# A change to a kernel

A Trainium2 kernel in raw Bass. Each change is traced through the code before it is run; then its result is given, and at the end why.

## The inputs

From the reference program:

~~~python
kernel_name = 'mk_perceiver_d2_seqx_r8_8bb12e'
~~~

The reference program's inputs, by name, type and shape:

~~~text
x: float32 [2, 128, 256]
ctx_512: float32 [2, 2048, 64]
L0_xattn_Wq: float32 [256, 256]
L0_xattn_Wkv_expand: float32 [512, 64]
L0_xattn_Wout: float32 [256, 256]
L0_attn_W_qkvz: float32 [12288, 256]
L0_attn_W_ba: float32 [64, 256]
L0_attn_conv_w: float32 [8192, 4]
L0_attn_dt_bias: float32 [32]
L0_attn_A_log: float32 [32]
L0_attn_norm_w: float32 [128]
L0_attn_W_out: float32 [256, 4096]
L0_ffn_w1: float32 [1024, 256]
L0_ffn_w2: float32 [256, 1024]
L1_xattn_Wq: float32 [2048, 256]
L1_xattn_w_kc_q: float32 [16, 128, 192]
L1_xattn_w_kc_kv: float32 [16, 128, 64]
L1_xattn_W_qr: float32 [16, 192, 64]
L1_xattn_W_kr: float32 [16, 64, 64]
L1_xattn_Wo: float32 [256, 2048]
L1_attn_W_kv_down: float32 [256, 64]
L1_attn_W_k_nope: float32 [64, 512]
L1_attn_W_k_rope: float32 [64, 256]
L1_attn_W_v: float32 [64, 512]
L1_attn_W_q_down: float32 [256, 192]
L1_attn_W_q_nope: float32 [192, 2048]
L1_attn_W_q_rope: float32 [192, 1024]
L1_attn_W_o: float32 [2048, 256]
L1_ffn_Wg: float32 [8, 256]
L1_ffn_W1: float32 [896, 256]
L1_ffn_W2: float32 [256, 896]
L1_ffn_W3: float32 [896, 256]
L1_ffn_A1: float32 [8, 32, 256]
L1_ffn_B1: float32 [8, 896, 32]
L1_ffn_A2: float32 [8, 32, 896]
L1_ffn_B2: float32 [8, 256, 32]
L1_ffn_A3: float32 [8, 32, 256]
L1_ffn_B3: float32 [8, 896, 32]
~~~

## The kernel

This version passes the check below. Parts that the changes do not touch are left out, as marked.

~~~python
from contextlib import ExitStack
import concourse.bass as bass
from concourse import mybir
F32 = mybir.dt.float32
BF16 = mybir.dt.bfloat16
U32 = mybir.dt.uint32
ALU = mybir.AluOpType
ACT = mybir.ActivationFunctionType
AX = mybir.AxisListType.X
P = 128
B = 2
D = 256
# ... lines 13 to 18 left out
G_QK, G_V, G_HD, TAPS = 16, 32, 128, 4
RATIO = G_V // G_QK
PAIRS = G_QK // 2
LEVELS = 7
# ... lines 23 to 32 left out
C_ID = 0
# ... lines 34 to 36 left out
C_LV = 512
C_LVT = C_LV + LEVELS * P
C_CQ = C_LVT + LEVELS * P
# ... lines 40 to 60 left out
def build(nc, a, upto=6):
# ... lines 62 to 66 left out
    with ctx:
        bk = [ctx.enter_context(nc.psum_tensor(f"bank{i}", [P, 512], F32))[:] for i in range(4)]
        scores = ctx.enter_context(nc.psum_tensor("scores", [P, 4, 512], F32))
        bk += [scores[:, i, :] for i in range(4)]
        X = sb("X", [P, B, D])
# ... lines 72 to 80 left out
        ident = cst[:, C_ID:C_ID + P]
# ... lines 82 to 108 left out
        def ln_tensor(n):
            nc.tensor.wait_ge(s["ln_xn"], B * (n + 1))
            for c in range(DC):
                for b in range(B):
                    last = nc.tensor.transpose(bk[7][:, c * TOK + b * P:c * TOK + (b + 1) * P],
                                               xn[:, b, c * P:(c + 1) * P], ident)
            last.then_inc(s["ln_tr"], 1)
        def ln_scalar(n):
            nc.scalar.wait_ge(s["ln_tr"], turned(n))
            nc.scalar.copy(xnT[:].rearrange("p c t -> p (c t)"), bk[7]).then_inc(s["ln_xT"], 1)
        env.update(ln_vector=ln_vector, ln_gpsimd=ln_gpsimd, ln_tensor=ln_tensor, ln_scalar=ln_scalar, turned=turned)
# ... lines 120 to 127 left out
        def prefetch(sp, stage):
# ... lines 129 to 132 left out
            elif stage == "b":
                env["w_c"]["load"](sp)
                env["w_d"]["load"](sp)
            elif stage in "de":
# ... lines 137 to 169 left out
def stage_a(nc, a, env, own):
    X, xnT, bk, ident, cst, s = (env[k] for k in ("X", "xnT", "bk", "ident", "cst", "s"))
# ... lines 172 to 187 left out
    S = sb("S", [P, B, 4, 4, P])
# ... lines 189 to 195 left out
    sc_mm, sc_masked, nmax_done, exp_done, tr_mm, tr_cp = (sem(n) for n in "sc_mm sc_masked nmax_done exp_done tr_mm tr_cp".split())
    rec_done, pv_mm, o_cp, ot_mm, ot_cp, y_mm = (sem(n) for n in "rec_done pv_mm o_cp ot_mm ot_cp y_mm".split())
    with nc.Block() as block:
# ... lines 199 to 215 left out
        def _(pe):
# ... lines 217 to 245 left out
            for b in range(B):
                for j in range(4):
                    n = 4 * b + j
                    pe.wait_ge(exp_done, n + 1)
                    for m in range(HG):
                        last = pe.transpose(bk[n][:, m * P:(m + 1) * P], S[:, b, j, m, :], ident)
                    last.then_inc(tr_mm, 1)
# ... lines 253 to 260 left out
            for c in range(DC):
                for b in range(B):
                    last = pe.transpose(bk[1][:, c * TOK + b * P:c * TOK + (b + 1) * P], o[:, b, c * P:(c + 1) * P], ident)
# ... lines 264 to 269 left out
            last.then_inc(y_mm, 1)
        @block.scalar
        def _(act):
            env["ln_scalar"](0)
            for n in range(4):
                act.wait_ge(kq_mm, n + 1)
                dst = (kT if n < 2 else qT)[:, 2 * (n % 2):2 * (n % 2) + 2, :].rearrange("p m t -> p (m t)")
                act.copy(dst, bk[1 + n]).then_inc(kq_cp, 1)
# ... lines 278 to 285 left out
            act.copy(oT[:].rearrange("p c t -> p (c t)"), bk[1]).then_inc(ot_cp, 1)
        @block.vector
        def _(dve):
# ... lines 289 to 300 left out
            for b in range(B):
                for j in range(4):
                    n = 4 * b + j
                    dve.wait_ge(tr_mm, n + 1)
# ... lines 305 to 307 left out
                dve.wait_ge(pv_mm, b + 1)
                dve.tensor_tensor(o[:, b, :].rearrange("p (m j e) -> p m j e", m=4, j=4),
                                  bk[4 * b][:, 0:D].rearrange("p (m j e) -> p m j e", m=4, j=4),
                                  rec[:, b].rearrange("p j m -> p m j").unsqueeze(3).to_broadcast([P, 4, 4, A_HD]),
                                  ALU.mult).then_inc(o_cp, 1)
            dve.wait_ge(y_mm, 1)
            link(dve.tensor_tensor(X[:].rearrange("p b d -> p (b d)"), X[:].rearrange("p b d -> p (b d)"), bk[2], ALU.add))
def early_b(a, sb, sem):
    w = dict(
        slab=[sb(f"b_slab{x}", [P, SLAB]) for x in range(2)], wz=[sb(f"b_wz{x}", [P, DC, 2 * P]) for x in range(2)],
        wo=[sb(f"b_wo{x}", [P, RATIO, D]) for x in range(2)], wba=sb("b_wba", [P, DC, 2 * G_V]),
        dtb=sb("b_dtb", [P, G_V]), alog=sb("b_alog", [P, G_V]), normw=sb("b_normw", [P, 1]),
        w_in=sem("b_w_in"), small_in=sem("b_small_in"), slab_in=[sem(f"b_slab_in{x}") for x in range(2)],
        wz_in=[sem(f"b_wz_in{x}") for x in range(2)], wo_in=[sem(f"b_wo_in{x}") for x in range(2)])
    def load(sp):
        sp.dma_start(w["wba"][:], a["b_wba"]).then_inc(w["w_in"], 16)
        sp.dma_start(w["dtb"][:], a["b_dt"].to_broadcast([P, G_V])).then_inc(w["small_in"], 16)
        sp.dma_start(w["alog"][:], a["b_alog"].to_broadcast([P, G_V])).then_inc(w["small_in"], 16)
        sp.dma_start(w["normw"][:], a["b_norm"]).then_inc(w["small_in"], 16)
        for x in range(2):
            sp.dma_start(w["slab"][x][:], a["b_slab"][x]).then_inc(w["slab_in"][x], 16)
            sp.dma_start(w["wz"][x][:].rearrange("p c n -> p (c n)"), a["b_wz"][x]).then_inc(w["wz_in"][x], 16)
            sp.dma_start(w["wo"][x][:].rearrange("p r n -> p (r n)"), a["b_wo"][x]).then_inc(w["wo_in"][x], 16)
    w["load"] = load
    return w
def stage_b(nc, a, env, own):
    X, xnT, bk, ident, cst, s, mhalf, ones = (env[k] for k in ("X", "xnT", "bk", "ident", "cst", "s", "mhalf", "ones"))
    vlink, plink, alink = env["dve_link"], env["pool_link"], env["act_link"]
    INV = G_HD ** -0.5
# ... lines 337 to 342 stand in the diff
        return [sb(f"{name}{x}", shape) for x in range(2)]
    def sem(name):
        env["used"].append(own.enter_context(nc.semaphore("b_" + name)))
        return env["used"][-1]
    w = env["w_b"]
    slab, wz, wo, wba, dtb, alog, normw = w["slab"], w["wz"], w["wo"], w["wba"], w["dtb"], w["alog"], w["normw"]
    w_in, small_in, slab_in, wz_in, wo_in = w["w_in"], w["small_in"], w["slab_in"], w["wz_in"], w["wo_in"]
    DT = sb("DT", [P, G_QK, 4 * P])
    beta = sb("beta", [P, G_QK, B, RATIO])
    gl = sb("gl", [P, G_QK, B, RATIO])
    t1, t2, t3 = sb("t1", [P, B, G_V]), sb("t2", [P, B, G_V]), sb("t3", [P, B, G_V])
    Gm = [sb(f"Gm{k}", [P, 4, P]) for k in range(4)]
    cpad = two("cpad", [P, 4, B, TAPS - 1 + P])
    yc, qkv = two("yc", [P, 4, B, P]), two("qkv", [P, 4, B, P])
    ssq, square = sb("ssq", [P, 2, 2, B]), two("square", [P, 4, P])
    Np, At, T, TT, Ys = two("Np", [P, 4, P]), two("At", [P, 4, P]), two("T", [P, 4, P]), two("TT", [P, 4, P]), two("Ys", [P, 4, P])
    Vh, vn, sz, hs = two("Vh", [P, 4, P]), two("vn", [P, 4, P]), two("sz", [P, 4, P]), two("hs", [P, 4, P])
    hT = two("hT", [P, 4, P])
    I4 = sb("I4", [P, 4, P])
    carrier = sb("carrier", [P, 2 * LEVELS])
    m8, r8 = sb("m8", [P, 2, 2, B]), sb("r8", [P, 2, 2, B])
    r2, vi = sb("r2", [P, 2, B]), sb("vi", [P, 2, B])
    rqs, rq2 = sb("rqs", [P, 2, B]), sb("rq2", [P, 2, B])
    nb = sb("nb", [P, 2, B, RATIO])
    so, hv, hr, hsc = two("so", [P, 4]), two("hv", [P, 4]), two("hr", [P, 4]), two("hsc", [P, 4])
    (i4_set, ba_mm, ba_act, ba_dve, gl_done, gm_done, dec_mm, dec_exp, dec_done, proj_mm, pads_set, pads_cp, conv_step,
     silu_done, sq_done, kk_mm, vt_mm, z_mm, qk_mm, sz_done, vh_done, norm_var, norm_pow, norm_done, np_done, at_done,
     mt_mm, t_reset, t_upd, tt_last, y_mm, y_cp, tr_mm, tt_cp, zz_mm, zt_mm, tv_mm, vn_done, o_mm, so_done, h_var, h_pow, h_done,
     ht_mm, ht_cp, yp_mm, x_acc) = (sem(n) for n in (
        "i4_set ba_mm ba_act ba_dve gl_done gm_done dec_mm dec_exp dec_done proj_mm pads_set pads_cp conv_step "
        "silu_done sq_done kk_mm vt_mm z_mm qk_mm sz_done vh_done norm_var norm_pow norm_done np_done at_done "
        "mt_mm t_reset t_upd tt_last y_mm y_cp tr_mm tt_cp zz_mm zt_mm tv_mm vn_done o_mm so_done h_var h_pow h_done "
        "ht_mm ht_cp yp_mm x_acc").split())
    PJ, PZ, PY, YZ, ZT = [bk[0], bk[1]], bk[2], bk[3], [bk[4], bk[6]], [bk[5], bk[7]]
    UP4 = cst[:, C_UP:C_UP + P].unsqueeze(1).to_broadcast([P, 4, P])
    def quad(ap):
        return ap.rearrange("p (u k) -> p u k", u=4)
    def mask(base, level):
        m = cst[:, base + level * P:base + (level + 1) * P].bitcast(U32)
        return m.unsqueeze(1).to_broadcast([P, 4, P])
# ... lines 383 to 387 left out
    with nc.Block() as block:
# ... lines 389 to 407 left out
            with sp.Fori(1, PAIRS - 1) as i:
                next_slabs(i)
                next_wz(i, 0)
                next_wo(i)
                next_wz(i, 1)
            next_wo(PAIRS - 1)
        @block.gpsimd
        def _(pool):
            for x in range(2):
                pool.memset(cpad[x][:], 0.0).then_inc(pads_set, 1)
            pool.wait_ge(s["cst_in"], 16)
            for u in range(4):
                pool.tensor_copy(I4[:, u, :], ident).then_inc(i4_set, 1)
            env["ln_gpsimd"](1)
            pool.wait_ge(i4_set, 4)
            for x in range(2):
                pool.tensor_copy(T[x][:], I4[:]).then_inc(t_reset, 1)
            def causal(i, x):
                pool.wait_ge(dec_exp, 2 * i + x + 1)
                t = DT[:, bass.ds(2 * i + x, 1), :].rearrange("p g (u k) -> p (g u) k", u=4)
                pool.tensor_tensor(t, t, UP4, ALU.mult).then_inc(dec_done, 1)
            with pool.Fori(0, PAIRS) as i:
                for x in range(2):
                    causal(i, x)
            def norm(i):
                pool.wait_ge(norm_var, i + 1)
                pool.tensor_tensor(r8[:].rearrange("p x q b -> p (x q b)"), m8[:].rearrange("p x q b -> p (x q b)"),
                                   mhalf[:, 0:8], ALU.pow).then_inc(norm_pow, 1)
            norm(0)
            def body(i, more):
                if more:
                    for x in range(2):
                        pool.wait_ge(tr_mm, 12 * i + 2 * LAST - 1 + x)
                        pool.tensor_tensor(T[x][:], I4[:], I4[:], ALU.mult).then_inc(t_reset, 1)
                    norm(i + 1)
                for x in range(2):
                    pool.wait_ge(h_var, 2 * i + x + 1)
                    pool.tensor_tensor(hr[x][:], hv[x][:], mhalf[:, 0:4], ALU.pow).then_inc(h_pow, 1)
            loop(pool, body)
        @block.tensor
        def _(pe):
            env["ln_tensor"](1)
            pe.wait_ge(w_in, 16)
            pe.wait_ge(s["ln_xT"], env["turned"](1))
            for b in range(B):
                for c in range(DC):
                    last = pe.matmul(bk[0][:, b * HB:(b + 1) * HB], xnT[:, c, b * P:(b + 1) * P], wba[:, c, :],
                                     start=(c == 0), stop=(c == DC - 1))
            last.then_inc(ba_mm, 1)
            def decays(f):
                for k in range(4):
                    pe.wait_ge(gm_done, 4 * f + k + 1)
                    if not isinstance(f, int):
                        pe.wait_ge(dec_exp, 4 * f + k - 3)
                    pe.matmul(bk[4 + k], cst[:, C_LOW:C_LOW + P], Gm[k][:].rearrange("p u k -> p (u k)"),
                              start=True, stop=True).then_inc(dec_mm, 1)
            def project(i, x, chunks=range(4)):
                if 0 in chunks:
                    pe.wait_ge(slab_in[x], 16 * i + 16)
                    if x or not isinstance(i, int) or i > 0:
                        pe.wait_ge(pads_cp, 2 * i + x)
                for ch in chunks:
                    for c in range(DC):
                        last = pe.matmul(PJ[ch // 2][:, ch % 2 * TOK:(ch % 2 + 1) * TOK],
                                         slab[x][:, (c * 4 + ch) * P:(c * 4 + ch + 1) * P], xnT[:, c, :],
# ... lines 473 to 486 stand in the diff
                                     qkv[x][:, 1, b, :], qkv[x][:, 0:2, b, :], start=True, stop=True)
                last.then_inc(kk_mm, 1)
            def gate(i, x):
                pe.wait_ge(wz_in[x], 16 * i + 16)
                if x:
                    pe.wait_ge(vh_done, 2 * i + 2)
                else:
                    pe.wait_ge(sq_done, i + 1)
                for b in range(B):
                    for c in range(DC):
                        last = pe.matmul(PZ[:, b * 2 * P:(b + 1) * 2 * P], xnT[:, c, b * P:(b + 1) * P], wz[x][:, c, :],
                                         start=(c == 0), stop=(c == DC - 1))
                last.then_inc(z_mm, 1)
            def values(i, x):
                if x:
                    pe.wait_ge(vh_done, 2 * i + 1)
                else:
                    pe.wait_ge(sz_done, 2 * i + 1)
                for b in range(B):
                    for r in range(RATIO):
                        u = b * RATIO + r
                        last = pe.transpose(PZ[:, u * P:(u + 1) * P], qkv[x][:, 2 + r, b, :], ident)
                last.then_inc(vt_mm, 1)
            def turn_m(i):
                for x in range(2):
                    pe.wait_ge(np_done, 2 * i + x + 1)
                    for u in range(4):
                        last = pe.transpose(YZ[x][:, u * P:(u + 1) * P], Np[x][:, u, :], ident)
                    last.then_inc(mt_mm, 1)
            def turn_h(i):
                for x in range(2):
                    pe.wait_ge(h_done, 2 * i + x + 1)
                    for u in range(4):
                        last = pe.transpose(ZT[x][:, u * P:(u + 1) * P], hs[x][:, u, :], ident)
                    last.then_inc(ht_mm, 1)
            def y_out(i):
                pe.wait_ge(ht_cp, 2 * i + 2)
                for x in range(2):
                    pe.wait_ge(wo_in[x], 16 * i + 16)
                for b in range(B):
                    for x in range(2):
                        for r in range(RATIO):
                            last = pe.matmul(PY[:, b * D:(b + 1) * D], hT[x][:, b * RATIO + r, :], wo[x][:, r, :],
                                             start=(x + r == 0), stop=(x + r == 2))
                last.then_inc(yp_mm, 1)
            pe.wait_ge(ba_dve, 1)
            project(0, 0)
            decays(0)
# ... lines 535 to 541 stand in the diff
            turn_m(0)
            def body(i, more):
# ... lines 544 to 556 stand in the diff
                    if lv == 1:
                        level_y(0)
                        level_y(1)
                        if more:
                            pe.wait_ge(at_done, 2 * i + 2)
                            project(i + 1, 0, (0, 1))
                        if again:
                            turn_h(i - 1)
                        if more:
                            project(i + 1, 0, (2, 3))
# ... lines 567 to 576 stand in the diff
                        project(i + 1, 1)
                    if lv == 4 and again:
                        y_out(i - 1)
                    if lv == 5:
                        gate(i, 1)
# ... lines 582 to 600 stand in the diff
                        last = pe.matmul(YZ[x][:, u * P:(u + 1) * P], TT[x][:, u, :], Vh[x][:, u, :], start=True, stop=True)
                    last.then_inc(tv_mm, 1)
                if more:
                    pe.wait_ge(pads_cp, 2 * i + 4)
                    for x in range(2):
                        key_products(i + 1, x)
                for x in range(2):
                    pe.wait_ge(vn_done, 2 * i + x + 1)
                    for u in range(4):
                        last = pe.matmul(ZT[x][:, u * P:(u + 1) * P], At[x][:, u, :], vn[x][:, u, :], start=True, stop=True)
                    last.then_inc(o_mm, 1)
                if more:
                    turn_m(i + 1)
            loop(pe, body)
            turn_h(PAIRS - 1)
            pe.wait_ge(x_acc, PAIRS - 1)
            y_out(PAIRS - 1)
        @block.scalar
        def _(act):
            env["ln_scalar"](1)
            act.wait_ge(small_in, 48)
            act.activation(alog[:], alog[:], ACT.Exp).then_inc(ba_act, 1)
            act.wait_ge(ba_mm, 1)
            act.activation(t1[:], bk[0][:, 0:B * HB].rearrange("p (b n) -> p b n", b=B)[:, :, 0:G_V], ACT.Exp, scale=-1.0).then_inc(ba_act, 1)
            act.wait_ge(ba_dve, 1)
            alink(act.activation(t3[:], t2[:], ACT.Abs))
            alink(act.activation(t3[:], t3[:], ACT.Exp, scale=-1.0))
            act.activation(t3[:], t3[:], ACT.Ln, bias=1.0).then_inc(ba_act, 1)
            def pads(i, x):
                act.wait_ge(proj_mm, 2 * i + x + 1)
                for k in range(2):
                    last = act.copy(cpad[x][:, 2 * k:2 * k + 2, :, TAPS - 1:].rearrange("p c b t -> p (c b) t"),
                                    PJ[k].rearrange("p (c t) -> p c t", t=P))
                last.then_inc(pads_cp, 1)
            def silu(i, x):
                act.wait_ge(conv_step, 32 * i + 16 * x + 16)
                act.activation(qkv[x][:].rearrange("p c b t -> p (c b t)"), yc[x][:].rearrange("p c b t -> p (c b t)"),
                               ACT.Silu).then_inc(silu_done, 1)
            def squares(i):
                for x in range(2):
                    act.wait_ge(qk_mm, 2 * i + x + 1)
                    for q in range(2):
                        for b in range(B):
                            n = 2 * q + b
                            last = act.activation(square[x][:, n, :], [PZ, PY][x][:, n * P:(n + 1) * P], ACT.Square,
                                                  accum_out=ssq[:, x, q, b:b + 1])
                last.then_inc(sq_done, 1)
            def gates(i, x):
                act.wait_ge(z_mm, 2 * i + x + 1)
                act.activation(sz[x][:].rearrange("p u k -> p (u k)"), PZ, ACT.Silu).then_inc(sz_done, 1)
            def values(i, x):
                if x == 0:
                    act.wait_ge(norm_done, i + 1)
                act.wait_ge(vt_mm, 2 * i + x + 1)
                for b in range(B):
                    last = act.activation(Vh[x][:, b * RATIO:(b + 1) * RATIO, :],
                                          quad(PZ)[:, b * RATIO:(b + 1) * RATIO, :], ACT.Copy, scale=vi[:, x, b:b + 1])
                last.then_inc(vh_done, 1)
            def turn_h(i):
                for x in range(2):
                    act.wait_ge(ht_mm, 2 * i + x + 1)
                    act.activation(hT[x][:], quad(ZT[x]), ACT.Copy, scale=normw[:, 0:1]).then_inc(ht_cp, 1)
            act.wait_ge(pads_set, 2)
            def decays(f):
                for k in range(4):
                    act.wait_ge(dec_mm, 4 * f + k + 1)
                    act.activation(DT[:, bass.ds(4 * f + k, 1), :].rearrange("p g k -> p (g k)"), bk[4 + k], ACT.Exp).then_inc(dec_exp, 1)
            pads(0, 0)
            decays(0)
            pads(0, 1)
            with act.Fori(1, G_QK // 4) as f:
                decays(f)
            silu(0, 0)
            silu(0, 1)
            squares(0)
            def body(i, more):
                again = not isinstance(i, int) or i > 0
# ... lines 678 to 684 stand in the diff
                    if lv == 1:
                        level_y(0)
                        level_y(1)
                        if again:
                            turn_h(i - 1)
# ... lines 690 to 707 stand in the diff
                    act.wait_ge(o_mm, 2 * i + x + 1)
                    for u in range(4):
                        last = act.activation(Ys[x][:, u, :], quad(ZT[x])[:, u, :], ACT.Square, accum_out=so[x][:, u:u + 1])
                    last.then_inc(so_done, 1)
            loop(act, body)
            turn_h(PAIRS - 1)
        @block.vector
        def _(dve):
            env["ln_vector"](1)
            dve.wait_ge(ba_act, 1)
            vlink(dve.tensor_scalar(alog[:], alog[:], -1.0, None, ALU.mult))
            dve.wait_ge(ba_act, 2)
            ba = bk[0][:, 0:B * HB].rearrange("p (b n) -> p b n", b=B)
            dve.tensor_tensor(t2[:], ba[:, :, G_V:HB], dtb[:].unsqueeze(1).to_broadcast([P, B, G_V]), ALU.add).then_inc(ba_dve, 1)
            vlink(dve.tensor_scalar(t1[:], t1[:], 1.0, None, ALU.add))
            vlink(dve.reciprocal(t1[:], t1[:]))
            for b in range(B):
                vlink(dve.tensor_scalar(beta[:, :, b, :], t1[:, b, :].rearrange("p (g r) -> p g r", r=RATIO), -INV * INV, None, ALU.mult))
            dve.wait_ge(ba_act, 3)
            vlink(dve.scalar_tensor_tensor(t3[:], t2[:], 0.0, t3[:], ALU.max, ALU.add))
            for b in range(B):
                dve.tensor_tensor(gl[:, :, b, :], t3[:, b, :].rearrange("p (g r) -> p g r", r=RATIO),
                                  alog[:].rearrange("p (g r) -> p g r", r=RATIO), ALU.mult).then_inc(gl_done, 1)
            dve.wait_ge(gl_done, 2)
            flat = gl[:].rearrange("p g b r -> p (g b r)")
            def decays(f):
                for k in range(4):
                    if not isinstance(f, int):
                        dve.wait_ge(dec_mm, 4 * f + k - 3)
                    dve.tensor_tensor(Gm[k][:], UP4, flat[:, bass.ds(16 * f + 4 * k, 4)].unsqueeze(2).to_broadcast([P, 4, P]),
                                      ALU.mult).then_inc(gm_done, 1)
            def conv(i, x, taps=range(TAPS)):
                if 0 in taps:
                    dve.wait_ge(pads_cp, 2 * i + x + 1)
                for n in taps:
                    for ch in range(4):
                        w = slab[x][:, DC * 4 * P + ch * TAPS + n:DC * 4 * P + ch * TAPS + n + 1]
                        src = cpad[x][:, ch, :, n:n + P]
                        if n == 0:
                            last = dve.tensor_scalar(yc[x][:, ch], src, w, None, ALU.mult)
                        else:
                            dve.wait_ge(conv_step, 32 * i + 16 * x + 4 * n + ch - 3)
                            last = dve.scalar_tensor_tensor(yc[x][:, ch], src, w, yc[x][:, ch], ALU.mult, ALU.add)
                        last.then_inc(conv_step, 1)
            decays(0)
            conv(0, 0)
            with dve.Fori(1, G_QK // 4) as f:
                decays(f)
            conv(0, 1)
            def wait_masks(signal, count, cell):
                dve.wait_ge(signal, count)
                dve.memset(carrier[:, cell:cell + 1], 0.0)
# ... lines 760 to 771 left out
            def keys(i):
                for x in range(2):
                    dve.wait_ge(kk_mm, 2 * i + x + 1)
                    dt = DT[:, bass.ds(2 * i + x, 1), :].rearrange("p g k -> p (g k)")
                    for b in range(B):
                        for r in range(RATIO):
                            u = b * RATIO + r
                            last = dve.scalar_tensor_tensor(Np[x][:, u, :], PJ[x][:, (2 * b + 1) * P:(2 * b + 2) * P], nb[:, x, b, r:r + 1],
                                                            dt[:, u * P:(u + 1) * P], ALU.mult, ALU.mult)
                    last.then_inc(np_done, 1)
            def attention(i):
                for x in range(2):
                    dt = DT[:, bass.ds(2 * i + x, 1), :].rearrange("p g (u k) -> p (g u) k", u=4)
                    for b in range(B):
                        last = dve.tensor_tensor(At[x][:, b * RATIO:(b + 1) * RATIO, :],
                                                 PJ[x][:, 2 * b * P:(2 * b + 1) * P].unsqueeze(1).to_broadcast([P, RATIO, P]),
                                                 dt[:, b * RATIO:(b + 1) * RATIO, :], ALU.mult)
                    last.then_inc(at_done, 1)
            def first_level(i):
                for x in range(2):
                    dve.wait_ge(t_reset, 2 * i + x + 1)
                    wait_masks(mt_mm, 2 * i + x + 1, x)
                    dve.copy_predicated(T[x][:], mask(C_LV, 0), quad(YZ[x])).then_inc(t_upd, 1)
            def add_y(i):
                dve.wait_ge(yp_mm, i + 1)
                dve.tensor_tensor(X[:].rearrange("p b d -> p (b d)"), X[:].rearrange("p b d -> p (b d)"), PY, ALU.add).then_inc(x_acc, 1)
            mean_squares(0)
            norm(0)
            norm_q(0)
            dve.wait_ge(dec_done, 2 * PAIRS)
            keys(0)
            first_level(0)
            attention(0)
            def body(i, more):
                again = not isinstance(i, int) or i > 0
                for lv in range(1, LEVELS):
                    for x in range(2):
                        if lv < LAST:
# ... lines 810 to 821 stand in the diff
                    dve.wait_ge(tv_mm, 2 * i + x + 1)
                    dve.tensor_tensor(vn[x][:], quad(YZ[x]), nb[:, x].rearrange("p b r -> p (b r)").unsqueeze(2).to_broadcast([P, 4, P]),
                                      ALU.mult).then_inc(vn_done, 1)
                if more:
                    norm(i + 1)
                    keys(i + 1)
                for x in range(2):
                    dve.wait_ge(so_done, 2 * i + x + 1)
                    vlink(dve.tensor_tensor(hv[x][:].rearrange("p (b r) -> p b r", b=B), so[x][:].rearrange("p (b r) -> p b r", b=B),
                                            rq2[:, x, :].unsqueeze(2).to_broadcast([P, B, RATIO]), ALU.mult))
                    dve.tensor_scalar(hv[x][:], hv[x][:], EPS, None, ALU.add).then_inc(h_var, 1)
                if more:
                    first_level(i + 1)
                    attention(i + 1)
                for x in range(2):
                    dve.wait_ge(h_pow, 2 * i + x + 1)
                    vlink(dve.tensor_tensor(hsc[x][:].rearrange("p (b r) -> p b r", b=B), hr[x][:].rearrange("p (b r) -> p b r", b=B),
                                            rqs[:, x, :].unsqueeze(2).to_broadcast([P, B, RATIO]), ALU.mult))
                    for u in range(4):
                        last = dve.scalar_tensor_tensor(hs[x][:, u, :], quad(ZT[x])[:, u, :], hsc[x][:, u:u + 1], sz[x][:, u, :],
                                                        ALU.mult, ALU.mult)
                    last.then_inc(h_done, 1)
                if more:
                    norm_q(i + 1)
            PER = 8
            body(0, True)
            with dve.Fori(1, PAIRS - 1) as i:
                vlink.enter(i, 1, PER)
                body(i, True)
                vlink.leave(PAIRS - 2)
# ... lines 852 to 860 left out
def stage_c(nc, a, env, own):
# ... lines 862 to 879 left out
    xq_done, tr_mm, tr_cp, h_mm, h_done, f_done, y_mm, idb = (sem(n) for n in "xq_done tr_mm tr_cp h_mm h_done f_done y_mm idb".split())
    with nc.Block() as block:
# ... lines 882 to 890 left out
        def _(act):
# ... lines 892 to 897 left out
            act.wait_ge(tr_mm, 1)
            act.copy(xqT[:, 0:DC, :].rearrange("p c t -> p (c t)"), bk[0].bitcast(BF16)[:, 0:DC * TOK]).then_inc(tr_cp, 1)
# ... lines 900 to 907 left out
            for n in range(2):
                act.wait_ge(tr_mm, 2 + n)
                act.copy(xqT[:, 4 * n:4 * n + 4, :].rearrange("p c t -> p (c t)"), bk[n].bitcast(BF16)).then_inc(tr_cp, 1)
        @block.tensor
        def _(pe):
# ... lines 913 to 920 left out
            last.then_inc(tr_mm, 1)
# ... lines 922 to 930 left out
            for n in range(2):
# ... lines 932 to 935 left out
                last.then_inc(tr_mm, 1)
# ... lines 937 to 942 left out
            last.then_inc(y_mm, 1)
        @block.vector
        def _(dve):
# ... lines 946 to 972 left out
            dve.wait_ge(y_mm, 1)
# ... lines 974 to 996 left out
    w.update(load=load, rotate_latents=rotate_latents)
    return w
def stage_d(nc, a, env, own):
    X, xnT, bk, ident, cst, s, scores = (env[k] for k in ("X", "xnT", "bk", "ident", "cst", "s", "scores"))
# ... lines 1001 to 1022 left out
    (kvt_mm, kvt_cp, f1_mm, f1_cp, f2_mm, rope_done, f3_mm, q_done, sc_mm, max_done, exp_done, rc_done, tr_mm,
     tr_act, tr_dve, pv_mm, ev_done, wkv_zero) = (sem(n) for n in (
         "kvt_mm kvt_cp f1_mm f1_cp f2_mm rope_done f3_mm q_done sc_mm max_done exp_done rc_done tr_mm "
# ... lines 1026 to 1032 left out
    with nc.Block() as block:
# ... lines 1034 to 1050 left out
        def _(pe):
            pe.wait_ge(env["w_d"]["kv_done"], 1)
            for g in range(KG):
                for j in range(4):
                    last = pe.transpose(scores[:, g, j * P:(j + 1) * P], KV[:, 4 * g + j].rearrange("p b d -> p (b d)"), ident)
# ... lines 1056 to 1081 left out
            def turn(m, b, g):
                if g >= 2:
                    pe.wait_ge(tr_act, 2 * m + g - 1)
                elif not (isinstance(m, int) and m == 0):
                    pe.wait_ge(tr_dve, 2 * m + g - 1)
                for j in range(4):
                    at = (4 * g + j) * P
                    last = pe.transpose(TP[g % 2][:, j * P:(j + 1) * P], Pr[b][:, at:at + P], ident)
                last.then_inc(tr_mm, 1)
# ... lines 1091 to 1101 left out
            def body(p, first, last_pair):
                for x in range(2):
                    for b in range(B):
                        n = 4 * p + 2 * x + b
                        nxt = (p, 1) if x == 0 else (p + 1, 0)
                        more = not (last_pair and x == 1)
# ... lines 1108 to 1120 left out
                        if more and b == 0:
                            front1(*nxt)
                        if more and b == 1:
# ... lines 1124 to 1126 left out
                        if more and b == 0:
# ... lines 1128 to 1134 left out
        def _(act):
            for g in range(KG):
                act.wait_ge(kvt_mm, g + 1)
                act.copy(KVT[:, g * 512:(g + 1) * 512], scores[:, g, :]).then_inc(kvt_cp, 1)
            env["ln_scalar"](3)
            def front1(p, x):
                act.wait_ge(f1_mm, 2 * p + x + 1)
                act.copy(qh[:], FB[:, 0:TOK])
                act.copy(wc[:].rearrange("p f d -> p (f d)"), FB[0:XQ, TOK:2 * TOK]).then_inc(f1_cp, 1)
            def front3(p, x):
                act.wait_ge(f3_mm, 2 * p + x + 1)
                act.copy(qp[x][0:LAT, :], FB[0:LAT, 0:P])
                act.copy(qp[x][LAT:P, :], FB[LAT:P, P:TOK]).then_inc(q_done, 1)
            def keep(m, h, b):
                act.wait_ge(rc_done, m + 1)
                act.wait_ge(pv_mm, m + 1)
                at = slice(h * LAT, (h + 1) * LAT) if isinstance(h, int) else bass.ds(h * LAT, LAT)
                act.activation(ctxc[:, b, at], CT[:, 0:LAT], ACT.Copy, scale=rc[:, b:b + 1]).then_inc(ev_done, 1)
            def turn(m):
                for g in range(2):
                    act.wait_ge(tr_mm, 4 * m + g + 1)
                    act.copy(Pt[g][:].rearrange("p j q -> p (j q)"), TP[g]).then_inc(tr_act, 1)
            front1(0, 0)
            front3(0, 0)
            def body(p, first, last_pair):
                for x in range(2):
                    for b in range(B):
                        n = 4 * p + 2 * x + b
                        nxt = (p, 1) if x == 0 else (p + 1, 0)
                        more = not (last_pair and x == 1)
                        if not (first and x == 0 and b == 0):
                            turn(n - 1)
                        if more:
# ... lines 1168 to 1177 left out
        def _(dve):
# ... lines 1179 to 1189 left out
            def turn(m):
                for g in range(2, KG):
                    dve.wait_ge(tr_mm, 4 * m + g + 1)
# ... lines 1193 to 1221 left out
    ct_mm, ct_cp, cl_mm, cl_cp, y_mm = (sem(n) for n in "ct_mm ct_cp cl_mm cl_cp y_mm".split())
    with nc.Block() as block:
        @block.tensor
        def _(pe):
            pe.wait_ge(tail_in, 48)
            for q in range(HP + 2):
                if q < HP:
                    if q >= 2:
                        pe.wait_ge(ct_cp, q - 1)
                    for b in range(B):
                        last = pe.transpose(bk[q % 2][:, b * P:(b + 1) * P], ctxc[:, b, q * P:(q + 1) * P], ident)
# ... lines 1233 to 1241 left out
                if q >= 2:
# ... lines 1243 to 1248 left out
                    last.then_inc(y_mm, 1)
        @block.scalar
        def _(act):
            for k in range(HP):
# ... lines 1253 to 1255 left out
                act.copy(ccT[k % 2][:], bk[k % 2][:, 0:TOK]).then_inc(ct_cp, 1)
        @block.vector
        def _(dve):
            for k in range(HP):
                dve.wait_ge(cl_mm, k + 1)
                if k >= 2:
                    dve.wait_ge(y_mm, k - 1)
                dve.tensor_copy(cl[k % 2][:].rearrange("p h t -> p (h t)"), bk[2 + k % 2]).then_inc(cl_cp, 1)
            dve.wait_ge(y_mm, HP)
# ... lines 1265 to 1291 left out
def stage_e(nc, a, env, own):
    X, xnT, bk, ident, cst, s = (env[k] for k in ("X", "xnT", "bk", "ident", "cst", "s"))
# ... lines 1294 to 1311 left out
    S, PT, oT = (two(n, [P, E_REP, P]) for n in ("S", "PT", "oT"))
    nmax, sums, rec = (two(n, [P, E_REP]) for n in ("nmax", "sums", "rec"))
    (kz, c_mm, c_cp, v_mm, v_cp, kn_mm, kr_mm, qn_mm, qr_mm, kn_cp, kr_cp, qn_cp, qr_cp, sc_mm, masked, nmax_done, exp_done,
     rec_done, norm_done, tr_mm, tr_cp, pv_mm, pv_cp, y_mm, x_acc) = (sem(n) for n in (
         "kz c_mm c_cp v_mm v_cp kn_mm kr_mm qn_mm qr_mm kn_cp kr_cp qn_cp qr_cp sc_mm masked nmax_done exp_done "
         "rec_done norm_done tr_mm tr_cp pv_mm pv_cp y_mm x_acc").split())
    KN, KR, QN, QR, SC = bk[0], bk[1], [bk[2], bk[3]], [bk[4], bk[5]], [bk[6], bk[7]]
    scale = (E_NOPE + E_ROPE) ** -0.5
    with nc.Block() as block:
# ... lines 1321 to 1330 left out
        def _(pe):
# ... lines 1332 to 1344 left out
            def project(n):
# ... lines 1346 to 1363 left out
                for k in range(NP):
                    if n:
                        pe.wait_ge(qr_cp, NP * (n - 1) + k + 1)
                        pe.wait_ge(x_acc, n - 1)
# ... lines 1368 to 1374 left out
            for n in range(E_KV):
# ... lines 1376 to 1392 left out
                for b in range(B):
                    pe.wait_ge(norm_done, B * n + b + 1)
                    for j in range(E_REP):
                        last = pe.transpose(SC[b][:, j * P:(j + 1) * P], S[b][:, j, :], ident)
                    last.then_inc(tr_mm, 1)
# ... lines 1398 to 1407 left out
                last.then_inc(y_mm, 1)
        @block.scalar
        def _(act):
            env["ln_scalar"](4)
            act.wait_ge(c_mm, 1)
            act.copy(kvcT[:], KN[0:LAT, 0:TOK]).then_inc(c_cp, 1)
            act.copy(qcT[:].rearrange("p c t -> p (c t)"), KR[0:QH, :]).then_inc(c_cp, 1)
            for b in range(B):
                act.wait_ge(v_mm, b + 1)
                act.copy(v[:, b, :], SC[b]).then_inc(v_cp, 1)
            def copies(n):
# ... lines 1419 to 1422 left out
                act.copy(knT[x][:], KN[:, 0:TOK]).then_inc(kn_cp, 1)
                for k in range(NP):
                    act.wait_ge(qn_mm, NP * n + k + 1)
                    act.copy(qnT[x][:, 2 * k:2 * k + 2, :].rearrange("p h t -> p (h t)"), QN[k]).then_inc(qn_cp, 1)
            copies(0)
            for n in range(E_KV):
# ... lines 1429 to 1436 left out
                for b in range(B):
                    act.wait_ge(pv_mm, B * n + b + 1)
                    if n:
                        act.wait_ge(y_mm, n)
                    act.copy(oT[b][:].rearrange("p j q -> p (j q)"), SC[b]).then_inc(pv_cp, 1)
        @block.vector
        def _(dve):
# ... lines 1444 to 1467 left out
            for n in range(E_KV):
                for b in range(B):
                    if n:
                        dve.wait_ge(tr_mm, B * (n - 1) + b + 1)
# ... lines 1472 to 1484 left out
                for b in range(B):
                    dve.wait_ge(tr_mm, B * n + b + 1)
                    dve.tensor_copy(PT[b][:].rearrange("p j q -> p (j q)"), SC[b]).then_inc(tr_cp, 1)
                dve.wait_ge(y_mm, n + 1)
                dve.tensor_tensor(X[:].rearrange("p b d -> p (b d)"), X[:].rearrange("p b d -> p (b d)"), QR[0], ALU.add).then_inc(x_acc, 1)
                dve.wait_ge(x_acc, n + 1)
# ... lines 1491 to 1505 left out
def stage_f(nc, a, env, own):
    X, xnT, bk, ident, cst, s = (env[k] for k in ("X", "xnT", "bk", "ident", "cst", "s"))
# ... lines 1508 to 1529 left out
    (lg_mm, nm_done, ex_done, mk_done, mt_mm, mt_cp, a_mm, am_done, base_mm, base_cp, x1_mm, x3_mm, h1_done, h3_done, g_done, gated,
     rw_done, rw_mm, rw_cp, x2_done, x2s_done, a2_mm, a2_done, ams_done, y_mm) = (sem(n) for n in (
         "lg_mm nm_done ex_done mk_done mt_mm mt_cp a_mm am_done base_mm base_cp x1_mm x3_mm h1_done h3_done g_done gated "
         "rw_done rw_mm rw_cp x2_done x2s_done a2_mm a2_done ams_done y_mm").split())
# ... lines 1534 to 1536 left out
    with nc.Block() as block:
# ... lines 1538 to 1541 left out
        def _(pe):
# ... lines 1543 to 1557 left out
            for e in range(EC):
                for kb in range(M_K * B):
                    last = pe.transpose(bk[e][:, kb * P:(kb + 1) * P], mk[:, kb].rearrange("p e r -> p (e r)")[:, e * P:(e + 1) * P], ident)
                last.then_inc(mt_mm, 1)
            pe.wait_ge(mt_cp, EC)
            for f in range(FCH):
# ... lines 1564 to 1578 left out
                if f == 0:
                    pe.wait_ge(rw_done, 1)
                    for k in range(M_K):
                        for b in range(B):
                            last = pe.matmul(bk[7][:, (k * B + b) * P:(k * B + b + 1) * P], rw[:, k, b:b + 1].to_broadcast([P, P]), ident,
# ... lines 1584 to 1597 left out
            for b in range(B):
# ... lines 1599 to 1602 left out
                last.then_inc(y_mm, 1)
        @block.scalar
        def _(act):
# ... lines 1606 to 1611 left out
            for e in range(EC):
                act.wait_ge(mt_mm, e + 1)
                act.copy(mkT[:, e, :], bk[e]).then_inc(mt_cp, 1)
            for f in range(FCH):
# ... lines 1616 to 1618 left out
                act.copy(base[f % 2][:].rearrange("p k t -> p (k t)"), bk[f % 2]).then_inc(base_cp, 1)
                act.wait_ge(h1_done, f + 1)
                act.activation(g1[f % 2][:], g1[f % 2][:], ACT.Silu).then_inc(g_done, 1)
                if f == 0:
                    act.wait_ge(rw_mm, 1)
                    act.copy(rwt[:], bk[7]).then_inc(rw_cp, 1)
        @block.vector
        def _(dve):
# ... lines 1627 to 1675 left out
            for b in range(B):
                dve.wait_ge(y_mm, b + 1)
                link(dve.tensor_tensor(X[:, b, :], bk[b][:, 0:D], X[:, b, :], ALU.add))
def _constants():
# ... lines 1680 to 1686 left out
    for level in range(LEVELS):
# ... lines 1688 to 1690 left out
        c[:, C_LVT + level * P:C_LVT + (level + 1) * P] = m.T
    inv = (1.0 / 10000.0 ** (np.arange(0, X_CQ, 2, dtype=np.float32) / X_CQ)).astype(np.float32)
    ang = np.repeat(i[:, None].astype(np.float32) * inv[None, :], 2, axis=-1)
    for half in range(2):
        cs = np.cos(ang[:, half * XQ:(half + 1) * XQ]).T
        sn = np.sin(ang[:, half * XQ:(half + 1) * XQ]).T * (-1.0 if half == 0 else 1.0)
# ... lines 1697 to 1701 left out
    cs, sn = np.cos(ang).T, np.sin(ang).T
# ... lines 1703 to 1715 left out
def kernel(**inputs):
# ... lines 1717 to 1723 left out
    conv = t["L0_attn_conv_w"]
    nq = G_QK * G_HD
    conv = np.stack([conv[0:nq].reshape(G_QK, P, TAPS), conv[nq:2 * nq].reshape(G_QK, P, TAPS)]
                    + [conv[2 * nq:].reshape(G_QK, RATIO, P, TAPS)[:, r] for r in range(RATIO)], 2)
    ba = t["L0_attn_W_ba"].reshape(G_QK, 2, RATIO, D).transpose(1, 0, 2, 3).reshape(2 * G_V, D)
    arrays = {
        "x": t["x"], "cst": cst, "rope": rope,
        "a_ctxT": ctx[:, 0:P].transpose(2, 0, 1),
        "a_wq": _kmajor(t["L0_xattn_Wq"].T), "a_wkv": t["L0_xattn_Wkv_expand"].T, "a_wo": _kmajor(t["L0_xattn_Wout"].T),
        "b_slab": np.concatenate([w[:, 0:4 * P].transpose(0, 3, 2, 1).reshape(G_QK, P, DC * 4 * P),
                                  conv.reshape(G_QK, P, 4 * TAPS)], 2),
        "b_wz": w[:, 4 * P:6 * P].transpose(0, 3, 2, 1).reshape(G_QK, P, DC * 2 * P),
        "b_wo": t["L0_attn_W_out"].T.reshape(G_QK, RATIO, P, D).transpose(0, 2, 1, 3).reshape(G_QK, P, RATIO * D),
        "b_wba": _kmajor(ba.T),
        "b_dt": t["L0_attn_dt_bias"].reshape(1, G_V), "b_alog": t["L0_attn_A_log"].reshape(1, G_V),
        "b_norm": t["L0_attn_norm_w"].reshape(P, 1),
        "c_w1": _kmajor(t["L0_ffn_w1"].T), "c_w2": _kmajor(t["L0_ffn_w2"].T),
# ... lines 1741 to 1745 left out
        "d_wo": t["L1_xattn_Wo"].T.reshape(X_H, X_K, D).transpose(1, 0, 2),
# ... lines 1747 to 1751 left out
        "f_wg": _kmajor(t["L1_ffn_Wg"].T),
        "f_w1": _kmajor(t["L1_ffn_W1"].T), "f_w3": _kmajor(t["L1_ffn_W3"].T), "f_w2": _kmajor(t["L1_ffn_W2"].T),
        "f_a1": _kmajor(t["L1_ffn_A1"].reshape(M_E * M_R, D).T), "f_a3": _kmajor(t["L1_ffn_A3"].reshape(M_E * M_R, D).T),
        "f_b1": _kmajor(t["L1_ffn_B1"].transpose(0, 2, 1).reshape(M_E * M_R, M_F)),
        "f_b3": _kmajor(t["L1_ffn_B3"].transpose(0, 2, 1).reshape(M_E * M_R, M_F)),
        "f_a2": _kmajor(t["L1_ffn_A2"].reshape(M_E * M_R, M_F).T),
# ... lines 1758 to 1768 left out
~~~

## The check

Each version is built for the chip and then run in the instruction-level simulator with its race detector on. The run must end, and the outputs must be finite and agree with the reference within bounds. A version can fail by a data race, a semaphore race, a deadlock, NaN or inf, wrong values, a read of memory that it has not written, or a refusal by the build. The simulator fills memory that was never written with NaN and refuses most reads of bytes that still belong to an earlier tile.

## Change 1, to the kernel above

~~~diff
--- before.py
+++ after.py
@@ -337,6 +337,7 @@
     EPS = 1e-6
     HB = 2 * G_V
     LAST = LEVELS - 1
+    HALF = P // 2
     def sb(name, shape, dt=F32):
         return own.enter_context(nc.sbuf_tensor("b_" + name, shape, dt))
     def two(name, shape):
@@ -473,14 +474,18 @@
                                          start=(c == 0), stop=(c == DC - 1))
                 if 3 in chunks:
                     last.then_inc(proj_mm, 1)
-            def squares(i):
-                for x in range(2):
-                    pe.wait_ge(silu_done, 2 * i + x + 1)
-                    for q in range(2):
-                        for b in range(B):
-                            n = 2 * q + b
-                            last = pe.transpose([PZ, PY][x][:, n * P:(n + 1) * P], qkv[x][:, q, b, :], ident)
-                    last.then_inc(qk_mm, 1)
+            def squares(i, x):
+                if not isinstance(i, int) or i > 0:
+                    if x == 0:
+                        pe.wait_ge(sz_done, 2 * i)
+                    elif not isinstance(i, int) or i > 1:
+                        pe.wait_ge(x_acc, i - 1)
+                pe.wait_ge(silu_done, 2 * i + x + 1)
+                for q in range(2):
+                    for b in range(B):
+                        n = 2 * q + b
+                        last = pe.transpose([PZ, PY][x][:, n * P:(n + 1) * P], qkv[x][:, q, b, :], ident)
+                last.then_inc(qk_mm, 1)
             def key_products(i, x):
                 for b in range(B):
                     last = pe.matmul(PJ[x][:, b * 2 * P:(b + 1) * 2 * P].rearrange("p (q k) -> p q k", q=2),
@@ -535,7 +540,8 @@
             project(0, 1)
             with pe.Fori(1, G_QK // 4) as f:
                 decays(f)
-            squares(0)
+            for x in range(2):
+                squares(0, x)
             for x in range(2):
                 key_products(0, x)
             pe.wait_ge(dec_exp, 2 * PAIRS)
@@ -544,13 +550,20 @@
                 again = not isinstance(i, int) or i > 0
                 for lv in range(1, LEVELS):
                     def level_y(x):
-                        pe.wait_ge(t_upd, 12 * i + 2 * (lv - 1) + x + 1)
+                        if lv < LAST:
+                            pe.wait_ge(t_upd, 12 * i + 2 * (lv - 1) + x + 1)
                         for u in range(4):
-                            last = pe.matmul(YZ[x][:, u * P:(u + 1) * P], Np[x][:, u, :], T[x][:, u, :], start=True, stop=True)
+                            if lv < LAST:
+                                last = pe.matmul(YZ[x][:, u * P:(u + 1) * P], Np[x][:, u, :], T[x][:, u, :], start=True, stop=True)
+                            else:
+                                last = pe.matmul(YZ[x][HALF:, u * P:u * P + HALF], Np[x][:HALF, u, HALF:], T[x][:HALF, u, :HALF],
+                                                 start=True, stop=True)
                         last.then_inc(y_mm, 1)
                     def level_turn(x):
                         if lv == 1 and again:
                             pe.wait_ge(ht_cp, 2 * i + x - 1)
+                        if lv == LAST:
+                            pe.wait_ge(t_upd, 12 * i + 2 * (lv - 1) + x + 1)
                         for u in range(4):
                             last = pe.transpose(ZT[x][:, u * P:(u + 1) * P], T[x][:, u, :], ident)
                         last.then_inc(tr_mm, 1)
@@ -567,10 +580,14 @@
                         level_turn(0)
                         level_turn(1)
                         gate(i, 0)
-                    else:
+                    elif lv < LAST:
                         for x in range(2):
                             level_y(x)
                             level_turn(x)
+                    else:
+                        for x in range(2):
+                            level_turn(x)
+                            level_y(x)
                     if lv in (2, 3):
                         values(i, lv - 2)
                     if lv == 2 and more:
@@ -582,19 +599,17 @@
                     for x in range(2):
                         pe.wait_ge(y_cp, 12 * i + 2 * (lv - 1) + x + 1)
                         pe.wait_ge(tt_cp, 12 * i + 2 * (lv - 1) + x + 1)
+                        if lv == LAST and more:
+                            squares(i + 1, x)
                         if lv < LAST:
                             for u in range(4):
                                 last = pe.matmul(YZ[x][:, u * P:(u + 1) * P], TT[x][:, u, :], Ys[x][:, u, :], start=True, stop=True)
                             last.then_inc(zz_mm, 1)
                         else:
                             for u in range(4):
-                                last = pe.matmul(YZ[x][:, u * P:(u + 1) * P], Ys[x][:, u, :], TT[x][:, u, :], start=True, stop=True)
+                                last = pe.matmul(YZ[x][:HALF, u * P + HALF:(u + 1) * P], Ys[x][HALF:, u, :HALF], TT[x][HALF:, u, HALF:],
+                                                 start=True, stop=True)
                             last.then_inc(zt_mm, 1)
-                if more:
-                    if again:
-                        pe.wait_ge(x_acc, i)
-                    pe.wait_ge(sz_done, 2 * i + 2)
-                    squares(i + 1)
                 for x in range(2):
                     pe.wait_ge(tt_last, 2 * i + x + 1)
                     for u in range(4):
@@ -678,7 +693,10 @@
                 for lv in range(1, LEVELS):
                     def level_y(x):
                         act.wait_ge(y_mm, 12 * i + 2 * (lv - 1) + x + 1)
-                        act.copy(Ys[x][:], quad(YZ[x])).then_inc(y_cp, 1)
+                        if lv < LAST:
+                            act.copy(Ys[x][:], quad(YZ[x])).then_inc(y_cp, 1)
+                        else:
+                            act.copy(Ys[x][HALF:, :, :HALF], quad(YZ[x])[HALF:, :, :HALF]).then_inc(y_cp, 1)
                     def level_turn(x):
                         act.wait_ge(tr_mm, 12 * i + 2 * (lv - 1) + x + 1)
                         act.copy(TT[x][:], quad(ZT[x])).then_inc(tt_cp, 1)
@@ -690,18 +708,22 @@
                         level_turn(0)
                         level_turn(1)
                         gates(i, 0)
-                    else:
+                    elif lv < LAST:
                         for x in range(2):
                             level_y(x)
                             level_turn(x)
+                    else:
+                        for x in range(2):
+                            level_turn(x)
+                            level_y(x)
                     if lv in (2, 3):
                         values(i, lv - 2)
                     if lv == 5:
                         gates(i, 1)
                     if more and lv in (1, 2):
                         pads(i + 1, lv - 1)
-                    if more and lv in (4, 6):
-                        silu(i + 1, lv // 2 - 2)
+                    if more and lv in (3, 5):
+                        silu(i + 1, (lv - 3) // 2)
                 if more:
                     squares(i + 1)
                 for x in range(2):
@@ -810,12 +832,12 @@
                             wait_masks(zz_mm, 10 * i + 2 * (lv - 1) + x + 1, 2 * lv + x)
                             dve.copy_predicated(T[x][:], mask(C_LV, lv), quad(YZ[x])).then_inc(t_upd, 1)
                         else:
-                            wait_masks(zt_mm, 2 * i + x + 1, 2 * lv + x)
-                            dve.copy_predicated(TT[x][:], mask(C_LVT, lv), quad(YZ[x])).then_inc(tt_last, 1)
+                            dve.wait_ge(zt_mm, 2 * i + x + 1)
+                            dve.tensor_copy(TT[x][:HALF, :, HALF:], quad(YZ[x])[:HALF, :, HALF:]).then_inc(tt_last, 1)
                     if lv == 4 and again:
                         add_y(i - 1)
-                    if more and lv in (2, 3, 4, 5):
-                        conv(i + 1, lv // 2 - 1, range(2, 4) if lv % 2 else range(0, 2))
+                    if more and lv in (1, 2, 3, 4):
+                        conv(i + 1, (lv - 1) // 2, range(0, 2) if lv % 2 else range(2, 4))
                 if more:
                     mean_squares(i + 1)
                 for x in range(2):
~~~

### Trace

1. Hunks in order.
- `HALF = P // 2` = 64, a Python constant.
- PE `squares(i)` becomes `squares(i, x)`; it touches PZ/PY, `sz_done`, `x_acc`, `silu_done`, `qk_mm`.
- The prologue calls `squares(0, x)` for both x.
- PE `level_y` at lv 6 uses a 64-row, 64-column block of YZ, Np and T, without its `t_upd` wait; `level_turn` takes that wait.
- PE order at lv 6 becomes `level_turn(x)`, then `level_y(x)`.
- PE `squares(i + 1, x)` moves into the lv 6 product loop; the zt product shrinks to a quadrant; the old `if more` block with its two waits goes.
- ACT `level_y` at lv 6 copies a quadrant; its order is swapped too; `silu(i+1, ·)` moves from lv 4, 6 to lv 3, 5.
- DVE's last update becomes a plain quadrant copy into TT, without `wait_masks`; conv moves from lv 2..5 to lv 1..4.
Pool code is unchanged.

2. Counts of `squares`. In body(0), `squares(1, 0)` waits `sz_done` 2, and `squares(1, 1)` has int i = 1, so it skips `x_acc`. No `y_out` has run yet in body 0, because `again` is false, so PY needs no `x_acc` wait there. In a middle trip i = 3, `squares(4, 0)` waits `sz_done` 8, which is `gates(3, 1)`, the last reader of PZ. `squares(4, 1)` waits `x_acc` 3, which is `add_y(2)`, after `y_out(2)` at lv 4. These equal the removed waits `x_acc, i` and `2 * i + 2`. PZ and PY are covered.

3. Does moving silu earlier overwrite qkv still being read? `silu(i+1, 0)` at lv 3 follows ACT `values(i, 1)`, which waits `vt_mm` 2i+2. PE turned qkv[0] for 2i+1 before that, and matmuls complete in program order by the Trainium skill's TensorE page. `silu(i+1, 1)` at lv 5 comes later still. Key products of pair i precede those transposes on PE. It closes at `act.wait_ge(vt_mm, 2 * i + x + 1)`.

4. Does moving conv earlier make a cycle? At lv 1 DVE finishes both T updates, then `conv(i+1, 0, range(0, 2))` waits `pads_cp` 2i+3. ACT gives that at the end of lv 1 after `gates(i, 0)`, which needs `z_mm` from `gate(i, 0)`, which needs `sq_done` i+1, already posted. The PE projection needs `at_done` 2i+2 from `attention(i)`, before this body. At lv 3 conv of x = 1 waits 2i+4, given at ACT lv 2 from PE `project(i+1, 1)`. ACT's silu at lv 3 waits for `conv_step` 32(i+1)+16, given by DVE lv 2. That is acyclic. The tap order (0,1), (2,3) comes from lv odd, then even, so the conv_step values stay in sequence.

5. Is the quadrant algebra right? With M = Np transposed and T block diagonal before lv 6, the needed block is T22 · M21 · T11. `level_y` gives lhsT `Np[:64, u, 64:]` transposed, times `T[:64, u, :64]`, that is M21 · T11, at rows 64..127, columns 0..63. The zt product is `Ys[64:, u, :64]` transposed times `TT[64:, u, 64:]`, giving (T22 · Y)ᵀ at rows 0..63, columns 64..127. DVE writes exactly that block of TT. The mask formula is left out, so equality with the old level-6 mask rests on its being the whole quadrant, as seven doubling levels over 128 suggest.

6. Operand legality: K = 64 operands both start at partition 0 for Y and both at 64 for zt; outputs start at 64 and 0. The Trainium skill's TensorE page allows tile positions at 0/32/64/96. Each output fits one bank, and every product is a single start/stop matmul, so cleared written-bits lose nothing. ACT reads only YZ[64:, ., :64], which was just written; DVE reads only [:64, ., 64:].

7. TT: ACT `level_turn` writes all of TT, PE waits `tt_cp`, zt reads rows 64.., `zt_mm` increments, then DVE writes rows 0..63. PE's later tv product waits `tt_last`. Ordered. The dropped `wait_masks` on this path guarded a predicated copy which no longer exists; the direct wait on `zt_mm` replaces it.

8. The swap at lv 6 concerns every reader of T[x]. PE now runs for x = 0: wait `t_upd` 12i+11, four `pe.transpose(ZT[x]..., T[x][:, u, :], ident)`, `last.then_inc(tr_mm, 1)`, then four matmuls with rhs `T[x][:HALF, u, :HALF]`, then `y_mm`. The question is who next writes T[x] and on what signal.

Pool's body has `pool.wait_ge(tr_mm, 12 * i + 2 * LAST - 1 + x)` followed by `pool.tensor_tensor(T[x][:], I4[:], I4[:], ALU.mult).then_inc(t_reset, 1)`.

9. Numbers for i = 0. tr_mm increments twice per level: levels 1..5 give 10, lv 6 x = 0 gives 11, x = 1 gives 12. Pool waits 0 + 12 - 1 + 0 = 11 for x = 0, and 12 for x = 1. So tr_mm 11 is exactly the lv 6 transpose of T[0]. In the old order, `level_y(0)` came before `level_turn(0)` on PE, so 11 also proved, by in-order completion, that the Y product had read T[0]. In the new order, `level_y(0)` follows the increment. At 11 Pool may overwrite all of T[0] while the matmuls still read rows 0..63, columns 0..63.

10. Is there any other order? Pool reaches this wait after `norm(0)` and, in body 0, nothing more precedes it. Between the two it waits on nothing: not `y_mm`, `y_cp` or `zt_mm`. For x = 1 the wait of 12 does cover `level_y(0)`, which is earlier in PE order, but not `level_y(1)`, and the T[0] write has already been released. For a middle trip i = 3 the wait is 47, again the transpose of T[0] alone. The norm and `h_var` waits come after the T writes in the same body, so they cannot delay this trip's writes. No edge runs from the PE reads to the Pool writes.

11. Effect: Pool's write is ready right when PE starts the Y products, so overlap is natural; if it landed first, T11 would be the identity and the values would also be wrong. On every schedule the pair is unordered, in bodies with `more` true, starting at body 0. The last body does no reset.

12. Weighing: squares, silu, conv, partial copies and matmul blocks close. The reset of T by Pool against the late `level_y` reads is an unordered write after read in SBUF, first met in body 0, and the race detector should report it before any value is compared. The forecast is a data race.

Verdict before the run: it fails with a data race (chance of passing: 4 in 100).

### Result

The version failed with a data race.

~~~text
RaceCondition: Single-core race (core 0)
WRITE(b_T0) without proper synchronization with prior op READ(b_T0) which is PE instruction #339, but this WRITE is only synchronized with PE instructions through #338.
Prior Instruction I-890 :  PE Matmult out=[dt.float32@scores_set+131072:[[2048, 64], [1, 64]]] in=[dt.float32@b_T0_set:[[512, 64], [1, 64]], dt.float32@b_Np0_set+64:[[512, 64], [1, 64]]] start_tensor_calc=True stop_tensor_calc=True tile_size=(64, 64) tile_position=(0, 64) 
Current Instruction I-547 :  PL TensorTensor wait:S[b_tr_mm]>=11 out=[dt.float32@b_T0_set:[[512, 128], [1, 512]]] in=[dt.float32@b_I4_set:[[512, 128], [1, 512]], dt.float32@b_I4_set:[[512, 128], [1, 512]]] op=AluOpType.mult  update:S[b_t_reset]++1
~~~

## Trying a fix

Steps 8 to 11 already found this: PE instruction #339 is the late `level_y(0)` read of `b_T0`, while Pool's write waits for `b_tr_mm>=11`, which reaches only #338. The reset has to wait for the Y product's own count.

~~~diff
--- before.py
+++ after.py
@@ -439,5 +439,5 @@
                 if more:
                     for x in range(2):
-                        pool.wait_ge(tr_mm, 12 * i + 2 * LAST - 1 + x)
+                        pool.wait_ge(y_mm, 12 * i + 2 * LAST - 1 + x)
                         pool.tensor_tensor(T[x][:], I4[:], I4[:], ALU.mult).then_inc(t_reset, 1)
                     norm(i + 1)
~~~

`y_mm` also rises twice per level, so level 6 gives 12i+11 and 12i+12. With `level_turn(x)` ahead of `level_y(x)` on PE, each count covers both reads of `T[x]`. PE needs no later Pool result to reach it, so no cycle arises. The moved silu, conv and squares also recount cleanly. The remaining risk is a second fault that the first one hid, in the quadrant copies or left-out lines, such as the slab loads. Chance of passing: 88 in 100.

The patched version passed the check.

The pass confirms that waiting on `y_mm` orders Pool's reset after the last read of `T[x]`; it leaves the chip untested. The patch cures the fault with no wait beyond the one needed. The only overlap it removes, that of the reset of `T[x]` with the level 6 Y product of the same x, is the race itself. Running `level_y(x)` first on PE again, with the `t_upd` wait moved back into it, is another place, but takes back the change's swap.

## Why change 1 failed

A wait on one engine's count covers only what that engine finished, or had itself waited for, before raising it. The code's order of increments gives this, together with the Trainium skill's TensorE page, by which matmuls complete in program order. Before the change `level_y` preceded `level_turn`, so `tr_mm` stood for both reads. A chip could feed identity data into the product; not run.

The trace in hindsight. The forecast was right, by the true cause. Steps 8 to 10 decided it, and they hold. Step 5 rested on the left-out mask formula, and step 11's remark on timing was a guess. The patched version keeps the quadrant products, the moved silu and conv and the new `squares` waits, so step 5's doubt closes for the simulator only; step 11's timing stays a guess.

To carry over. When two reads of one buffer are swapped on an engine, find every other engine that waits, directly or through another count, on the formerly later read's semaphore before overwriting that buffer, and check that the count still covers the read now issued last.
